# A change to a kernel

A Trainium2 kernel in raw Bass. Each change is traced through the code before it is run; then its result is given, and at the end why.

## The inputs

From the reference program:

~~~python
kernel_name = 'mk_adaln_d1_jaxref_r8_50d014'
~~~

The reference program's inputs, by name, type and shape:

~~~text
L0_attn_X: float32 [1, 1024, 256]
L0_attn_W_in: float32 [768, 256]
L0_attn_b_in: float32 [768]
L0_attn_W_out: float32 [256, 256]
L0_attn_b_out: float32 [256]
L0_ffn_w1: float32 [704, 256]
L0_ffn_w2: float32 [704, 256]
L0_ffn_w3: float32 [256, 704]
L0_c: float32 [1, 256]
L0_wmod: float32 [256, 1536]
~~~

## The kernel

This version passes the check below. Parts that the changes do not touch are left out, as marked.

~~~python
from contextlib import ExitStack
import numpy as np
import concourse.bass as bass
from concourse import mybir
F32 = mybir.dt.float32
F32R = mybir.dt.float32r
ALU = mybir.AluOpType
ACT = mybir.ActivationFunctionType
P = 128
S, D = 1024, 256
TILES = S // P
KC = D // P
ROT = D // 2
HALF = ROT // 2
HID = 704
FULL = HID // P
REST = HID - FULL * P
HC = FULL + 1
NH = 2
PAIRS = TILES // 2
N = S // NH
KEEP_WARM = 4
WARM_UP = 11
EPS = 1e-5
MIN_NORM = 1e-12
QUANT_EPS = 1e-8
MIN_GATE = 0.25
SA, CA, GA, SB, CB, GB = range(6)
def adaln_block(nc, x_in, w_in_t, b_in, b_q_cols, w_out_t, b_out_cols, w1_t, w2_t, w3_t, c_cols, wmod,
# ... lines 30 to 32 left out
    with ctx:
        def sb(name, shape, dt=F32):
            return ctx.enter_context(nc.sbuf_tensor(name, shape, dt))
        def early_sb(name, shape, dt=F32):
            return early.enter_context(nc.sbuf_tensor(name, shape, dt))
        def sem(name):
            return ctx.enter_context(nc.semaphore(name))
# ... lines 40 to 51 left out
        silu_c = sb("silu_c", [P, KC])
        mod = sb("mod", [P, 6, KC])
        scale1 = sb("scale1", [P, KC])
        scale2 = sb("scale2", [P, KC])
# ... lines 56 to 99 left out
        wa = early_sb("wa", [P, KC, D])
        qc = early_sb("qc", [P, 2, N])
        qx = early_sb("qx", [P, 2, N])
        q = early_sb("q", [P, KC, S])
        early.close()
        sig = sb("sig", [P, 3, N])
        hid = sb("hid", [P, 3, N])
        hid_hi = sb("hid_hi", [P, HC, S], F32R)
        hid_lo = sb("hid_lo", [P, FULL, S], F32R)
        bank = [ctx.enter_context(nc.psum_tensor(f"bank{i}", [P, 512], F32)) for i in range(8)]
        misc = bank[7]
        MOD0, G0, GB_ROW = 0, 32, D
        kv_bank = [bank[(4, 5, 0, 1)[t % 4]] for t in range(TILES)]
        q_bank = [(bank[2], bank[3]), (bank[4], bank[5])]
        y_bank = [bank[0], bank[1], bank[6], bank[2]]
        turn_bank = [[bank[i] for i in (0, 1, 2, 3)], [bank[i] for i in (3, 0, 1, 0)]]
        up_bank = [(bank[4], bank[5]), (bank[6], bank[7]), (bank[2], bank[3])]
        down_bank = [bank[i] for i in (0, 1, 4, 5, 6, 7, 2, 3)]
        x_loaded = [sem(f"x_loaded{i}") for i in range(3)]
        c_loaded, ident_loaded, bcol_loaded, brow_loaded = (
            sem("c_loaded"), sem("ident_loaded"), sem("bcol_loaded"), sem("brow_loaded"))
        wm_a_loaded, wm_ga_loaded, wm_b_loaded = sem("wm_a_loaded"), sem("wm_ga_loaded"), sem("wm_b_loaded")
        w_kv_loaded, w_q_loaded, w_out_loaded = sem("w_kv_loaded"), sem("w_q_loaded"), sem("w_out_loaded")
        ropek_loaded, ropeq_loaded = [sem("cosk_loaded"), sem("sink_loaded")], [sem("cosq_loaded"), sem("sinq_loaded")]
        ffn_loaded = [sem("w1_loaded"), sem("w2_loaded"), sem("w3_loaded")]
        out_stored = sem("out_stored")
        brow_zeroed, exponent_set, ones_set = sem("brow_zeroed"), sem("exponent_set"), sem("ones_set")
        sig_c_ready, silu_ready = sem("sig_c_ready"), sem("silu_ready")
        mod_summed, mod_a_ready, mod_ga_ready, mod_b_ready = (
            sem("mod_summed"), sem("mod_a_ready"), sem("mod_ga_ready"), sem("mod_b_ready"))
        gate_parts, gate_sized, gate_ready, shift_ready, rows_src_ready = (
            sem("gate_parts"), sem("gate_sized"), sem("gate_ready"), sem("shift_ready"), sem("rows_src_ready"))
        rows_spread, rows_ready = sem("rows_spread"), sem("rows_ready")
        stats_ready, aggr_ready, var_ready, rstd_ready, norm_ready = (
            sem("stats_ready"), sem("aggr_ready"), sem("var_ready"), sem("rstd_ready"), sem("norm_ready"))
        xn_ready, turned, hm_ready, hm_hi_ready, hm_lo_ready = (
            sem("xn_ready"), sem("turned"), sem("hm_ready"), sem("hm_hi_ready"), sem("hm_lo_ready"))
        w_hi_ready, w_lo_ready, brow_hi_ready, brow_lo_ready = (
            sem("w_hi_ready"), sem("w_lo_ready"), sem("brow_hi_ready"), sem("brow_lo_ready"))
        kv_done, kv_in_ready, squares_done = sem("kv_done"), sem("kv_in_ready"), sem("squares_done")
        rope_k_parts, rope_k_ready, kv_pass_ready, kv_rot_ready = (
            sem("rope_k_parts"), sem("rope_k_ready"), sem("kv_pass_ready"), sem("kv_rot_ready"))
        ssq_min_ready, rnorm_ready = sem("ssq_min_ready"), sem("rnorm_ready")
        a_summed, a_ready, wa_ready = sem("a_summed"), sem("a_ready"), sem("wa_ready")
        q_rot_done, q_pass_done, q_crossed, qc_ready, qs_ready, q_rot_ready, q_pass_ready = (
            sem("q_rot_done"), sem("q_pass_done"), sem("q_crossed"), sem("qc_ready"), sem("qs_ready"),
            sem("q_rot_ready"), sem("q_pass_ready"))
        res_scaled, res_added, res_ready, y_done, x1_ready = (
            sem("res_scaled"), sem("res_added"), sem("res_ready"), sem("y_done"), sem("x1_ready"))
        abs_done, gamma_summed, thr_ready, sign_ready = (
            sem("abs_done"), sem("gamma_summed"), sem("thr_ready"), sem("sign_ready"))
        w1_below_ready, w2_below_ready, w3_below_ready = (
            sem("w1_below_ready"), sem("w2_below_ready"), sem("w3_below_ready"))
        quant_ready = sem("quant_ready")
        up_done, sig_ready, hid_ready, hid_hi_ready, hid_lo_ready = (
            sem("up_done"), sem("sig_ready"), sem("hid_ready"), sem("hid_hi_ready"), sem("hid_lo_ready"))
        down_done, ffn_scaled, out_ready = sem("down_done"), sem("ffn_scaled"), sem("out_ready")
        ORDER = [(h, j) for h in range(NH) for j in range(HC)]
        def cols(h):
            return slice(h * N, (h + 1) * N)
        def pair_cols(i):
            return slice(2 * i * P, 2 * (i + 1) * P)
        def below(i):
            buf, (_, k, n) = (below_a, below_b, below_a)[i], (w1, w2, w3)[i].shape
            return buf[:, 0:k * n].rearrange("p (k n) -> p k n", n=n)
        def unit_rows(j):
            return slice(0, P if j < FULL else REST)
        block = ctx.enter_context(nc.Block())
        @block.sync
        def _(sp):
            xv = x_in.rearrange("(p t) d -> p t d", t=TILES)
            wv = w_in_t.rearrange("(k p) n -> p k n", p=P)
            wmv = wmod.rearrange("(k p) n -> p k n", p=P)
            sp.dma_start(x[:, 0:2, :], xv[:, 0:2, :]).then_inc(x_loaded[0], 16)
            sp.dma_start(wm[:, :, 0:GA * D], wmv[:, :, 0:GA * D]).then_inc(wm_a_loaded, 16)
            sp.dma_start(x[:, 2:4, :], xv[:, 2:4, :]).then_inc(x_loaded[1], 16)
            sp.dma_start(w_in[:, :, 0:2 * D], wv[:, :, 0:2 * D]).then_inc(w_kv_loaded, 16)
            sp.dma_start(x[:, 4:8, :], xv[:, 4:8, :]).then_inc(x_loaded[2], 16)
            sp.dma_start(wm[:, :, GA * D:SB * D], wmv[:, :, GA * D:SB * D]).then_inc(wm_ga_loaded, 16)
            sp.dma_start(w1[:, :, :], w1_t.rearrange("(k p) n -> p k n", p=P)).then_inc(ffn_loaded[0], 16)
            sp.dma_start(cosk[:, :, :], cos_tok.rearrange("(p t) d -> p t d", t=TILES)).then_inc(ropek_loaded[0], 16)
            sp.dma_start(sink[:, :, :, :], sin_tok.rearrange("(p t) (a d) -> p t a d", t=TILES, a=2)
                         ).then_inc(ropek_loaded[1], 16)
            sp.dma_start(w_in[:, :, 2 * D:], wv[:, :, 2 * D:]).then_inc(w_q_loaded, 16)
            sp.dma_start(w2[:, :, :], w2_t.rearrange("(k p) n -> p k n", p=P)).then_inc(ffn_loaded[1], 16)
            sp.dma_start(cosq[:, :], cos_feat).then_inc(ropeq_loaded[0], 16)
            sp.dma_start(sinq[:, :], sin_feat).then_inc(ropeq_loaded[1], 16)
            sp.dma_start(w_out[:, :, :], w_out_t.rearrange("(k p) n -> p k n", p=P)).then_inc(w_out_loaded, 16)
            sp.dma_start(wm[:, :, SB * D:], wmv[:, :, SB * D:]).then_inc(wm_b_loaded, 16)
            sp.dma_start(w3[:, 0:FULL, :], w3_t[0:FULL * P, :].rearrange("(k p) n -> p k n", p=P)
                         ).then_inc(ffn_loaded[2], 16)
            for r in (0, REST):
                sp.dma_start(w3[r:r + REST, FULL, :], w3_t[FULL * P:, :]).then_inc(ffn_loaded[2], 16)
            ov = out.rearrange("(p t) d -> p t d", t=TILES)
            stores = [(0, 2), (2, 4), (4, 6), (6, 7), (7, 8)]
            for t0, t1 in stores:
                sp.wait_ge(out_ready, t1)
                sp.dma_start(ov[:, t0:t1, :], x[:, t0:t1, :]).then_inc(out_stored, 16)
            sp.wait_ge(out_stored, 16 * len(stores))
        @block.scalar
        def _(act):
# ... lines 201 to 206 left out
            for r in (0, 32):
                act.dma_start(brow[r:r + 1, :], b_in[:, 0:2 * D]).then_inc(brow_loaded, 16)
            act.dma_start(bq[:, :], b_q_cols).then_inc(bcol_loaded, 16)
            act.dma_start(bo[:, :], b_out_cols).then_inc(bcol_loaded, 16)
            def modulate(layer, i):
                n = layer * PAIRS + i
                act.wait_ge(turned, n + 1)
                shift_c, scale_c = (SA, scale1) if layer == 0 else (SB, scale2)
                if layer == 1:
                    act.wait_ge(hm_lo_ready, PAIRS)
                for k in range(KC):
                    nc.scalar.activation(hm[:, k, pair_cols(i)], turn_bank[layer][i][:, k * 2 * P:(k + 1) * 2 * P],
                                         ACT.Identity, bias=mod[:, shift_c, k:k + 1], scale=scale_c[:, k:k + 1]
                                         ).then_inc(hm_ready, 1)
            def norm_apply(layer, i):
                src = (x, x1)[layer]
                act.wait_ge(norm_ready, layer * PAIRS + i + 1)
                if layer == 1:
                    act.wait_ge(res_scaled, i + 1)
                    act.wait_ge(xn_ready, TILES + 2 * i)
                for t in (2 * i, 2 * i + 1):
                    nc.scalar.activation(xn[:, t, :], src[:, t, :], ACT.Identity, bias=neg_mean_rstd[:, layer, t:t + 1],
                                         scale=rstd[:, layer, t:t + 1]).then_inc(xn_ready, 1)
            act.wait_ge(w_kv_loaded, 16)
            nc.scalar.activation(w_hi[:, :, 0:2 * D], w_in[:, :, 0:2 * D], ACT.Identity).then_inc(w_hi_ready, 1)
            act.wait_ge(brow_loaded, 32)
            nc.scalar.activation(brow_r[:, :], brow[:, :], ACT.Identity).then_inc(brow_hi_ready, 1)
            act.wait_ge(mod_a_ready, 2)
            modulate(0, 0)
            modulate(0, 1)
            def spread_rows(i, src, r):
                act.wait_ge(rows_spread, i)
                nc.scalar.activation(rows[:, r, :], src, ACT.Identity).then_inc(rows_ready, 1)
            def abs_sums(i):
                act.wait_ge(ffn_loaded[i], 48 if i == 2 else 16)
                if i < 2:
                    parts = [(slice(0, P), slice(0, KC))]
                else:
                    act.wait_ge(w_lo_ready, 2)
                    parts = [(slice(0, P), slice(0, FULL)), (slice(0, REST), slice(FULL, HC))]
                for m, (rows_, chunks) in enumerate(parts):
                    magnitudes = below(i) if i < 2 else w_in[:, :, :].rearrange("p k (h n) -> p (k h) n", n=D)
                    nc.scalar.activation(magnitudes[rows_, chunks, :], (w1, w2, w3)[i][rows_, chunks, :], ACT.Abs,
                                         accum_out=abs_sum[rows_, i + m:i + m + 1]).then_inc(abs_done, 1)
            abs_sums(0)
            norm_apply(0, 2)
            norm_apply(0, 3)
            modulate(0, 2)
            for t in range(TILES):
                act.wait_ge(kv_done, t + 1)
                nc.scalar.activation(kv_in[:, t, :], kv_bank[t][:, :], ACT.Identity).then_inc(kv_in_ready, 1)
                act.wait_ge(kv_in_ready, t + 1)
                if t > 0:
                    act.wait_ge(squares_done, t)
                nc.scalar.activation(sq_junk[:, :], kv_in[:, t, 0:D], ACT.Square,
                                     accum_out=ssq[:, t:t + 1]).then_inc(squares_done, 1)
                if t == 1:
                    modulate(0, 3)
                if t == 3:
                    for r in range(2):
# ... lines 267 to 271 left out
            def q_pass(h):
                act.wait_ge(q_pass_done, h + 1)
                act.wait_ge(bcol_loaded, 32)
                nc.scalar.activation(q[:, 1, cols(h)], q_bank[h][1][:, :], ACT.Identity, bias=bq[:, 1:2]
                                     ).then_inc(q_pass_ready, 1)
            def q_cross(h):
                act.wait_ge(q_rot_done, h + 1)
                act.wait_ge(bcol_loaded, 32)
                for a0, b0 in ((HALF, 0), (0, HALF)):
                    nc.scalar.activation(qx[b0:b0 + HALF, h, :], q_bank[h][0][a0:a0 + HALF, :], ACT.Identity,
                                         bias=bq[a0:a0 + HALF, 0:1]).then_inc(q_crossed, 1)
            q_cross(0)
            act.wait_ge(thr_ready, 4)
            act.wait_ge(abs_done, 2)
            nc.scalar.activation(below(1), w2[:, :, :], ACT.Sign, bias=nthr[:, 1:2], scale=-1.0).then_inc(sign_ready, 1)
            q_pass(0)
            q_cross(1)
            act.wait_ge(sign_ready, 1)
            nc.scalar.activation(below(1), below(1), ACT.Relu).then_inc(w2_below_ready, 1)
            q_pass(1)
            abs_sums(2)
            norm_apply(1, 0)
            act.wait_ge(mod_b_ready, 2)
            modulate(1, 0)
            modulate(1, 1)
            spread_rows(3, misc[:, GB_ROW:GB_ROW + D], 3)
            norm_apply(1, 2)
            def hid_hi_part(n):
                h, j = ORDER[n]
                r = unit_rows(j)
                act.wait_ge(hid_ready, n + 1)
                nc.scalar.activation(hid_hi[r, j, cols(h)], hid[r, n % 3, :], ACT.Identity).then_inc(hid_hi_ready, 1)
            for n, (h, j) in enumerate(ORDER):
                r = unit_rows(j)
                act.wait_ge(up_done, n + 1)
                if n >= 3:
                    act.wait_ge(hid_ready, n - 2)
                nc.scalar.activation(sig[r, n % 3, :], up_bank[n % 3][0][r, :], ACT.Sigmoid).then_inc(sig_ready, 1)
                if n == 0:
                    norm_apply(1, 3)
                if n >= 1:
                    hid_hi_part(n - 1)
                if n in (1, 2):
                    modulate(1, n + 1)
            hid_hi_part(len(ORDER) - 1)
        @block.vector
        def _(dve):
            nc.vector.memset(brow[:, :], 0.0).then_inc(brow_zeroed, 1)
            def norm_stats(layer, i):
                src = (x, x1)[layer]
                n = layer * TILES + 2 * i
                for t in (2 * i, 2 * i + 1):
                    nc.vector.bn_stats(stats[:, layer, t, :], src[:, t, :]).then_inc(stats_ready, 1)
                for m, t in enumerate((2 * i, 2 * i + 1)):
                    dve.wait_ge(stats_ready, n + m + 1)
                    nc.vector.bn_aggr(meanvar[:, layer, t, :], stats[:, layer, t, :]).then_inc(aggr_ready, 1)
                dve.wait_ge(aggr_ready, n + 2)
                nc.vector.tensor_scalar(var_eps[:, layer, 2 * i:2 * i + 2], meanvar[:, layer, 2 * i:2 * i + 2, 1],
                                        EPS, None, ALU.add).then_inc(var_ready, 1)
                nc.vector.tensor_scalar(neg_mean[:, layer, 2 * i:2 * i + 2], meanvar[:, layer, 2 * i:2 * i + 2, 0],
                                        -1.0, None, ALU.mult).then_inc(var_ready, 1)
            def norm_apply(layer, i):
                dve.wait_ge(rstd_ready, layer * PAIRS + i + 1)
                if layer == 1:
                    dve.wait_ge(res_scaled, i + 1)
                    dve.wait_ge(xn_ready, TILES + 2 * i)
                for t in (2 * i, 2 * i + 1):
                    nc.vector.tensor_scalar(xn[:, t, :], (x, x1)[layer][:, t, :], meanvar[:, layer, t, 0:1],
                                            rstd[:, layer, t:t + 1], ALU.subtract, ALU.mult).then_inc(xn_ready, 1)
            def split_hm(layer, i):
                n = layer * PAIRS + i + 1
                cs = pair_cols(i)
                dve.wait_ge(hm_ready, KC * n)
                nc.vector.tensor_copy(hm_hi[:, :, cs], hm[:, :, cs]).then_inc(hm_hi_ready, 1)
                dve.wait_ge(hm_hi_ready, n)
                nc.vector.tensor_tensor(hm_lo[:, :, cs], hm[:, :, cs], hm_hi[:, :, cs].bitcast(F32), ALU.subtract
                                        ).then_inc(hm_lo_ready, 1)
            def gate(n, v, r):
                g, s = mod[:, v, :], n
                nc.vector.tensor_scalar(gate_sign[:, s, :], g, 0.0, 2.0, ALU.is_ge, ALU.mult).then_inc(gate_parts, 1)
                nc.vector.tensor_scalar(gate_neg[:, s, :], g, -1.0, MIN_GATE, ALU.mult, ALU.max
                                        ).then_inc(gate_parts, 1)
                dve.wait_ge(gate_parts, 2 * n + 2)
                nc.vector.tensor_tensor(gate_size[:, s, :], gate_neg[:, s, :], g, ALU.max).then_inc(gate_sized, 1)
                dve.wait_ge(gate_sized, n + 1)
                nc.vector.scalar_tensor_tensor(rows_src[:, r, :], gate_sign[:, s, :], -1.0, gate_size[:, s, :],
                                               ALU.add, ALU.mult).then_inc(gate_ready, 1)
            def threshold(i):
                dve.wait_ge(gamma_summed, i + 1)
                for dst, sign in ((thr, 1), (nthr, -1)):
                    nc.vector.tensor_scalar(dst[:, i:i + 1], misc[:, G0 + i:G0 + i + 1], sign * 0.5 / (HID * D),
                                            sign * 0.5 * QUANT_EPS, ALU.mult, ALU.add).then_inc(thr_ready, 1)
            def misc_cols(v0, v1):
                return misc[:, MOD0 + v0 * KC:MOD0 + v1 * KC]
            dve.wait_ge(x_loaded[0], 16)
            norm_stats(0, 0)
            dve.wait_ge(sig_c_ready, 1)
            nc.vector.tensor_tensor(silu_c[:, :], c[:, :], sig_c[:, :], ALU.mult).then_inc(silu_ready, 1)
            norm_apply(0, 0)
            dve.wait_ge(x_loaded[1], 16)
            norm_stats(0, 1)
            dve.wait_ge(mod_summed, 1)
            nc.vector.tensor_scalar(scale1[:, :], misc_cols(CA, GA), 1.0, None, ALU.add).then_inc(mod_a_ready, 1)
            nc.vector.tensor_copy(mod[:, SA, :], misc_cols(SA, CA)).then_inc(mod_a_ready, 1)
            norm_apply(0, 1)
            split_hm(0, 0)
            dve.wait_ge(x_loaded[2], 16)
# ... lines 379 to 381 left out
            threshold(0)
            dve.wait_ge(mod_summed, 2)
            nc.vector.tensor_copy(mod[:, GA, :], misc_cols(GA, SB)).then_inc(mod_ga_ready, 1)
            dve.wait_ge(bcol_loaded, 32)
            dve.wait_ge(mod_a_ready, 2)
            nc.vector.tensor_tensor(shift[:, :], mod[:, SA, :], bo[:, :], ALU.add).then_inc(shift_ready, 1)
            dve.wait_ge(mod_ga_ready, 1)
            gate(0, GA, 2)
            dve.wait_ge(gate_ready, 1)
# ... lines 391 to 395 left out
            def quantise(i, k0, k1):
                w = (w1, w2, w3)[i]
                dst = w3q[:, k0:k1, :] if i == 2 else w12q[:, k0:k1, i * HID:(i + 1) * HID]
                dve.wait_ge(thr_ready, 2 * i + 2)
                dve.wait_ge((w1_below_ready, w2_below_ready, w3_below_ready)[i], 1)
                nc.vector.scalar_tensor_tensor(dst, w[:, k0:k1, :], thr[:, i:i + 1], below(i)[:, k0:k1, :],
                                               ALU.is_gt, ALU.subtract).then_inc(quant_ready, 1)
# ... lines 403 to 418 left out
            def norm_guard(i):
                dve.wait_ge(squares_done, 2 * i + 2)
                nc.vector.tensor_scalar(ssq_min[:, 2 * i:2 * i + 2], ssq[:, 2 * i:2 * i + 2], MIN_NORM * MIN_NORM,
                                        None, ALU.max).then_inc(ssq_min_ready, 1)
            def times_v(i):
                s = slice(2 * i % 4, 2 * i % 4 + 2)
                dve.wait_ge(rope_k_ready, i + 1)
                nc.vector.tensor_tensor(kv[:, 2 * i:2 * i + 2, 0:ROT],
                                        kr[:, s, :, :].rearrange("p t a d -> p t (a d)"),
                                        kv_in[:, 2 * i:2 * i + 2, D:D + ROT], ALU.mult).then_inc(kv_rot_ready, 1)
# ... lines 429 to 441 left out
            norm_guard(2)
            times_v(2)
            threshold(1)
            rope_k(3)
            norm_guard(3)
            def q_cos(h):
                dve.wait_ge(q_crossed, 2 * h + 2)
                nc.vector.scalar_tensor_tensor(qc[:, h, :], q_bank[h][0][:, :], bq[:, 0:1], cosq[:, cols(h)],
                                               ALU.add, ALU.mult).then_inc(qc_ready, 1)
            def q_sin(h):
                nc.vector.tensor_tensor(qx[:, h, :], qx[:, h, :], sinq[:, cols(h)], ALU.mult).then_inc(qs_ready, 1)
            for r in ropeq_loaded:
                dve.wait_ge(r, 16)
            q_cos(0)
            times_v(3)
            q_sin(0)
            dve.wait_ge(a_summed, PAIRS)
            nc.vector.tensor_copy(a[:, :], bank[6][:, 0:KC]).then_inc(a_ready, 1)
            dve.wait_ge(a_ready, 1)
            dve.wait_ge(w_out_loaded, 16)
            dve.wait_ge(rows_ready, 3)
            for k in range(KC):
                nc.vector.scalar_tensor_tensor(wa[:, k, :], w_out[:, k, :], a[:, k:k + 1], rows[:, 2, :],
                                               ALU.mult, ALU.mult).then_inc(wa_ready, 1)
            dve.wait_ge(mod_summed, 3)
            nc.vector.tensor_copy(mod[:, SB:, :].rearrange("p v k -> p (v k)"), misc_cols(SB, 6)
                                  ).then_inc(mod_b_ready, 1)
            nc.vector.tensor_scalar(scale2[:, :], misc_cols(CB, GB), 1.0, None, ALU.add).then_inc(mod_b_ready, 1)
            q_cos(1)
            q_sin(1)
            quantise(1, 0, 1)
            def add_y(i):
                dve.wait_ge(y_done, i + 1)
                dve.wait_ge(res_ready, i + 1)
                pair = x1[:, 2 * i:2 * i + 2, :].rearrange("p t d -> p (t d)")
                nc.vector.tensor_tensor(pair, y_bank[i][:, :], pair, ALU.add).then_inc(x1_ready, 1)
                dve.wait_ge(x1_ready, i + 1)
            add_y(0)
            norm_stats(1, 0)
            add_y(1)
            norm_stats(1, 1)
            dve.wait_ge(mod_b_ready, 1)
            gate(1, GB, 3)
            threshold(2)
            quantise(1, 1, 2)
            norm_apply(1, 1)
            split_hm(1, 0)
            add_y(2)
            norm_stats(1, 2)
            split_hm(1, 1)
            add_y(3)
            norm_stats(1, 3)
            def product(n):
                h, j = ORDER[n]
                first, second = up_bank[n % 3]
                r = unit_rows(j)
                dve.wait_ge(sig_ready, n + 1)
                if n >= 3:
                    dve.wait_ge(hid_lo_ready, n - 2)
                    dve.wait_ge(hid_hi_ready, n - 2)
                src = second[:, :] if j < FULL else first[REST:P, :]
                nc.vector.tensor_tensor(hid[r, n % 3, :], src, sig[r, n % 3, :], ALU.mult).then_inc(hid_ready, 1)
            def hid_lo_part(n):
                h, j = ORDER[n]
                r = unit_rows(j)
                dve.wait_ge(hid_hi_ready, n + 1)
                lo = hid_lo[:, j, cols(h)] if j < FULL else hid_hi[REST:P, FULL, cols(h)]
                nc.vector.tensor_tensor(lo, hid[r, n % 3, :], hid_hi[r, j, cols(h)].bitcast(F32),
                                        ALU.subtract).then_inc(hid_lo_ready, 1)
            for n in range(len(ORDER)):
                product(n)
                if n >= 1:
                    hid_lo_part(n - 1)
                if n in (1, 2):
                    split_hm(1, n + 1)
                if n == 6:
                    quantise(2, 0, HC)
            hid_lo_part(len(ORDER) - 1)
            dve.wait_ge(rows_ready, 4)
            for t in range(TILES):
                dve.wait_ge(down_done, t + 1)
                nc.vector.tensor_tensor(x[:, t, :], down_bank[t][:, 0:D], rows[:, 3, :], ALU.mult
                                        ).then_inc(ffn_scaled, 1)
                dve.wait_ge(ffn_scaled, t + 1)
                nc.vector.tensor_tensor(x[:, t, :], x[:, t, :], x1[:, t, :], ALU.add).then_inc(out_ready, 1)
        @block.gpsimd
        def _(pool):
            nc.gpsimd.memset(minus_half[:, :], -0.5).then_inc(exponent_set, 1)
            nc.gpsimd.memset(ones[:, :], 1.0).then_inc(ones_set, 1)
            nc.gpsimd.memset(ones_r[:, :].bitcast(F32), 1.0).then_inc(ones_set, 1)
            def inv_std(layer, i):
                pool.wait_ge(var_ready, 2 * (layer * PAIRS + i + 1))
                pair = slice(2 * i, 2 * i + 2)
                nc.gpsimd.tensor_tensor(rstd[:, layer, pair], var_eps[:, layer, pair], minus_half[:, :], ALU.pow
                                        ).then_inc(rstd_ready, 1)
                pool.wait_ge(rstd_ready, layer * PAIRS + i + 1)
                nc.gpsimd.tensor_tensor(neg_mean_rstd[:, layer, pair], neg_mean[:, layer, pair], rstd[:, layer, pair],
                                        ALU.mult).then_inc(norm_ready, 1)
            pool.wait_ge(exponent_set, 1)
            inv_std(0, 0)
            inv_std(0, 1)
            def w_lo_part(n, cs):
                pool.wait_ge(w_hi_ready, n)
                nc.gpsimd.tensor_tensor(w_lo[:, :, cs], w_in[:, :, cs], w_hi[:, :, cs].bitcast(F32), ALU.subtract
                                        ).then_inc(w_lo_ready, 1)
            w_lo_part(1, slice(0, 2 * D))
            pool.wait_ge(brow_hi_ready, 1)
            pool.wait_ge(w_lo_ready, 1)
            nc.gpsimd.tensor_tensor(brow_r[32:33, :], brow[32:33, :], brow_r[32:33, :].bitcast(F32), ALU.subtract
                                    ).then_inc(brow_lo_ready, 1)
            pool.wait_ge(brow_lo_ready, 1)
            inv_std(0, 2)
            inv_std(0, 3)
            def residual(i, *steps):
                ts = slice(2 * i, 2 * i + 2)
                def row(r):
                    return rows[:, r, :].unsqueeze(1).to_broadcast([P, 2, D])
                if 0 in steps:
                    if i == 0:
                        pool.wait_ge(rows_ready, 2)
                    pool.wait_ge(xn_ready, 2 * i + 2)
                    nc.gpsimd.tensor_tensor(x1[:, ts, :], xn[:, ts, :], row(0), ALU.mult).then_inc(res_scaled, 1)
                if 1 in steps:
                    pool.wait_ge(res_scaled, i + 1)
                    nc.gpsimd.tensor_tensor(x1[:, ts, :], x1[:, ts, :], x[:, ts, :], ALU.add).then_inc(res_added, 1)
                if 2 in steps:
                    pool.wait_ge(res_added, i + 1)
                    nc.gpsimd.tensor_tensor(x1[:, ts, :], x1[:, ts, :], row(1), ALU.add).then_inc(res_ready, 1)
            def rope_k_sum(i):
                s = slice(2 * i % 4, 2 * i % 4 + 2)
                pool.wait_ge(rope_k_parts, 3 * (i + 1))
                if i >= 2:
                    pool.wait_ge(kv_rot_ready, i - 1)
                nc.gpsimd.tensor_tensor(kr[:, s, :, :], kc[:, s, :, :], ks[:, s, :, :], ALU.add).then_inc(rope_k_ready, 1)
            def inv_norm(i):
                pool.wait_ge(ssq_min_ready, i + 1)
                nc.gpsimd.tensor_tensor(rnorm[:, 2 * i:2 * i + 2], ssq_min[:, 2 * i:2 * i + 2],
                                        minus_half[:, :], ALU.pow).then_inc(rnorm_ready, 1)
            def q_sum(h):
                pool.wait_ge(qc_ready, h + 1)
                pool.wait_ge(qs_ready, h + 1)
                nc.gpsimd.tensor_tensor(q[:, 0, cols(h)], qc[:, h, :], qx[:, h, :], ALU.add).then_inc(q_rot_ready, 1)
            def flags_below(i):
                pool.wait_ge(thr_ready, 2 * i + 2)
                nc.gpsimd.tensor_scalar(below(i), (w1, w2, w3)[i][:, :, :], nthr[:, i:i + 1], None, ALU.is_lt
                                        ).then_inc((w1_below_ready, w2_below_ready, w3_below_ready)[i], 1)
            pool.wait_ge(abs_done, 1)
            flags_below(0)
            rope_k_sum(0)
            inv_norm(0)
            w_lo_part(2, slice(2 * D, 3 * D))
            residual(0, 0)
            rope_k_sum(1)
            inv_norm(1)
            residual(0, 1)
            rope_k_sum(2)
            inv_norm(2)
            residual(0, 2)
            rope_k_sum(3)
            inv_norm(3)
            residual(1, 0, 1)
            q_sum(0)
            residual(1, 2)
            q_sum(1)
            residual(2, 0)
            inv_std(1, 0)
            residual(2, 1)
            inv_std(1, 1)
            residual(2, 2)
            residual(3, 0, 1, 2)
            inv_std(1, 2)
            inv_std(1, 3)
            pool.wait_ge(quant_ready, KC)
            flags_below(2)
        @block.tensor
        def _(pe):
            def mod_columns(v0, v1, signal=True):
                for m in range(v0 * KC, v1 * KC):
                    for k in range(KC):
                        last = nc.tensor.matmul(misc[:, MOD0 + m:MOD0 + m + 1], wm[:, k, m * P:(m + 1) * P],
                                                silu_c[:, k:k + 1], start=(k == 0), stop=(k == KC - 1))
                if signal:
                    last.then_inc(mod_summed, 1)
            def turn(layer, i, first=False):
                if first:
                    pe.wait_ge(ident_loaded, 16)
                pe.wait_ge(xn_ready, layer * TILES + 2 * i + 2)
                for k in range(KC):
                    for e in range(2):
                        at = (k * 2 + e) * P
                        last = nc.tensor.transpose(turn_bank[layer][i][:, at:at + P],
                                                   xn[:, 2 * i + e, k * P:(k + 1) * P], ident[:, :])
                last.then_inc(turned, 1)
            def kv_tiles(*tiles):
                def term(t, x_part, w_part, first=False):
                    for k in range(KC):
                        nc.tensor.matmul(kv_bank[t][:, :], x_part[:, k, t * P:(t + 1) * P], w_part[:, k, 0:2 * D],
                                         start=(first and k == 0), stop=False)
                for t in tiles:
                    if t in (2, 3):
                        pe.wait_ge(hm_ready, KC * (t - 1))
                    if t >= 4:
                        pe.wait_ge(kv_in_ready, t - 3)
                    pe.wait_ge(hm_hi_ready, t // 2 + 1)
                    pe.wait_ge(w_hi_ready, 1)
                    term(t, hm_hi, w_hi, first=True)
                for t in tiles:
                    pe.wait_ge(hm_lo_ready, t // 2 + 1)
                    term(t, hm_lo, w_hi)
                for t in tiles:
                    pe.wait_ge(w_lo_ready, 1)
                    term(t, hm_hi, w_lo)
                    pe.wait_ge(brow_lo_ready, 1)
                    nc.tensor.matmul(kv_bank[t][:, :], ones_r[:, 0:P], brow_r[:, :], start=False, stop=True
                                     ).then_inc(kv_done, 1)
            def spread(dst, r):
                for k in range(KC):
                    last = nc.tensor.transpose(dst[:, k * P:(k + 1) * P],
                                               rows_src[:, r, k:k + 1].to_broadcast([P, P]), ident[:, :])
                return last
            def gamma(i):
                pe.wait_ge(abs_done, i + 1)
                if i > 0:
                    pe.wait_ge(thr_ready, 2 * i)
                g = misc[:, G0 + i:G0 + i + 1]
                if i < 2:
                    nc.tensor.matmul(g, ones[:, :], abs_sum[:, i:i + 1], start=True, stop=True).then_inc(gamma_summed, 1)
                else:
                    pe.wait_ge(abs_done, 4)
                    nc.tensor.matmul(g, ones[:, :], abs_sum[:, 2:3], start=True, stop=False)
                    nc.tensor.matmul(g, ones[0:REST, :], abs_sum[0:REST, 3:4], start=False, stop=True
                                     ).then_inc(gamma_summed, 1)
            def a_pair(i):
                if i == 0:
                    pe.wait_ge(rows_ready, 2)
                pe.wait_ge(kv_rot_ready, i + 1)
                pe.wait_ge(kv_pass_ready, i + 1)
                pe.wait_ge(rnorm_ready, i + 1)
                for t in (2 * i, 2 * i + 1):
                    for m in range(KC):
                        last = nc.tensor.matmul(bank[6][:, m:m + 1], kv[:, t, m * P:(m + 1) * P], rnorm[:, t:t + 1],
                                                start=(t == 0 and m == 0), stop=(t == TILES - 1 and m == KC - 1))
                last.then_inc(a_summed, 1)
            def keep_warm(dst, n):
                for _ in range(n):
                    nc.tensor.matmul(dst[:, :], ones_r[:, 0:P], ones_r[:, :], start=True, stop=True)
            pe.wait_ge(ones_set, 2)
            keep_warm(bank[6], WARM_UP)
            turn(0, 0, first=True)
            pe.wait_ge(silu_ready, 1)
            pe.wait_ge(wm_a_loaded, 16)
            mod_columns(SA, GA)
            keep_warm(bank[6], KEEP_WARM)
            turn(0, 1)
            kv_tiles(0, 1)
            pe.wait_ge(wm_ga_loaded, 16)
            pe.wait_ge(mod_a_ready, 2)
            mod_columns(GA, SB)
            gamma(0)
            turn(0, 2)
# ... lines 702 to 706 left out
            kv_tiles(3)
            kv_tiles(4)
            pe.wait_ge(hm_ready, KC * PAIRS)
            spread(bank[3][:, 0:D], 2).then_inc(rows_spread, 1)
            kv_tiles(5)
            kv_tiles(6)
            kv_tiles(7)
            a_pair(0)
            a_pair(1)
            def q_part(h, m, done):
                cs = slice(2 * D + m * P, 2 * D + (m + 1) * P)
                terms = [(w_hi, hm_hi), (w_hi, hm_lo), (w_lo, hm_hi)]
                for i, (w, t) in enumerate(terms):
                    if i == 2:
                        pe.wait_ge(w_lo_ready, 2)
                    for k in range(KC):
                        last = nc.tensor.matmul(q_bank[h][m][:, :], w[:, k, cs], t[:, k, cols(h)],
                                                start=(i == 0 and k == 0), stop=(i == 2 and k == KC - 1))
                last.then_inc(done, 1)
            pe.wait_ge(w_hi_ready, 2)
            q_part(0, 0, q_rot_done)
            gamma(1)
            a_pair(2)
            pe.wait_ge(rows_ready, 3)
            q_part(0, 1, q_pass_done)
            pe.wait_ge(kv_in_ready, 6)
            q_part(1, 0, q_rot_done)
            pe.wait_ge(wm_b_loaded, 16)
            pe.wait_ge(thr_ready, 4)
            mod_columns(SB, GB, False)
            a_pair(3)
            mod_columns(GB, 6)
            q_part(1, 1, q_pass_done)
            def y_pair(i):
                if i < 2:
                    pe.wait_ge(kv_in_ready, TILES)
                if i == 3:
                    pe.wait_ge(qc_ready, 1)
                pe.wait_ge(q_rot_ready, i // 2 + 1)
                pe.wait_ge(q_pass_ready, i // 2 + 1)
                for e in range(2):
                    for k in range(KC):
                        t = 2 * i + e
                        last = nc.tensor.matmul(y_bank[i][:, e * D:(e + 1) * D], q[:, k, t * P:(t + 1) * P],
                                                wa[:, k, :], start=(k == 0), stop=(k == KC - 1))
                last.then_inc(y_done, 1)
            pe.wait_ge(wa_ready, KC)
            for i in range(3):
                y_pair(i)
            pe.wait_ge(mod_b_ready, 2)
            gamma(2)
            turn(1, 0)
            y_pair(3)
            pe.wait_ge(x1_ready, 1)
            turn(1, 1)
            pe.wait_ge(gate_ready, 2)
            pe.wait_ge(thr_ready, 6)
            spread(misc[:, GB_ROW:GB_ROW + D], 3).then_inc(rows_spread, 1)
            def up(n, cs):
                h, j = ORDER[n]
                if n >= 3:
                    pe.wait_ge(hid_ready, n - 2)
                if n == 2:
                    pe.wait_ge(x1_ready, 4)
                    pe.wait_ge(hm_ready, KC * (PAIRS + 1))
                c0 = (j * P, (FULL + 1 + j) * P)
                for m in range(2 if j < FULL else 1):
                    for i, t in enumerate((hm_hi, hm_lo)):
                        for k in range(KC):
                            last = nc.tensor.matmul(up_bank[n % 3][m][:, cs], w12q[:, k, c0[m]:c0[m] + P],
                                                    t[:, k, h * N + cs.start:h * N + cs.stop], start=(i == 0 and k == 0),
                                                    stop=(i == 1 and k == KC - 1))
                return last
            pe.wait_ge(quant_ready, 2 * KC)
            pe.wait_ge(hm_lo_ready, PAIRS + 1)
            pe.wait_ge(qc_ready, 2)
            up(0, slice(0, 2 * P))
            pe.wait_ge(rows_ready, 4)
# ... lines 785 to 802 left out
            for t in range(TILES):
# ... lines 804 to 809 left out
                for j in range(HC):
                    n = HC * (t // (TILES // NH)) + j + 1
                    pe.wait_ge(hid_hi_ready, n)
                    if j == FULL:
                        pe.wait_ge(hid_lo_ready, n)
                    last = nc.tensor.matmul(down_bank[t][:, 0:D], hid_hi[:, j, t * P:(t + 1) * P], w3q[:, j, :],
                                            start=(j == 0), stop=(j == FULL))
                    if j < FULL:
                        pe.wait_ge(hid_lo_ready, n)
                        nc.tensor.matmul(down_bank[t][:, 0:D], hid_lo[:, j, t * P:(t + 1) * P], w3q[:, j, :],
                                         start=False, stop=False)
                last.then_inc(down_done, 1)
def rope_tables():
    inv_freq = (np.float32(1.0) / np.float32(10000.0) ** (np.arange(0, ROT, 2, dtype=np.float32) / np.float32(ROT)))
    freqs = np.arange(S, dtype=np.float32)[:, None] * inv_freq.astype(np.float32)[None, :]
    return np.cos(freqs).astype(np.float32), np.sin(freqs).astype(np.float32)
def kernel(**inputs):
# ... lines 827 to 853 left out
    arrays = {n: np.ascontiguousarray(v) for n, v in arrays.items()}
    nc = bacc.Bacc("TRN2", target_bir_lowering=False, num_devices=1)
    args = [nc.dram_tensor(n, v.shape, mybir.dt.from_np(v.dtype), kind="ExternalInput").ap()
            for n, v in arrays.items()]
    out = nc.dram_tensor("out", (S, D), F32, kind="ExternalOutput").ap()
# ... lines 859 to 862 left out
~~~

## The check

Each version is built for the chip and then run in the instruction-level simulator with its race detector on. The run must end, and the outputs must be finite and agree with the reference within bounds. A version can fail by a data race, a semaphore race, a deadlock, NaN or inf, wrong values, a read of memory that it has not written, or a refusal by the build. The simulator fills memory that was never written with NaN and refuses most reads of bytes that still belong to an earlier tile. The race detector takes semaphore waits and drains, with what follows from them, as order. Queue order serves between TensorE's matmuls and transposes, except in the row-tile case below; on another engine it does not order a compute instruction's write after an earlier compute instruction's read, whatever the distance. It also counts as data races, when nothing orders them, two engines on one PSUM bank and 32-partition quadrant, reads included; two matmuls from different row tiles of one tiling mode into one bank and quadrant; and two Pool instructions in which different Q7 cores both read or both write the same 16 partitions, the cores being counted from each operand's start partition. A wait on an engine's compute instruction covers its earlier compute instructions. Most reads of SBUF or PSUM bytes last written under another tensor's name are refused, padding included.

## Change 1, to the kernel above

~~~diff
--- before.py
+++ after.py
@@ -125,8 +125,8 @@
         out_stored = sem("out_stored")
         brow_zeroed, exponent_set, ones_set = sem("brow_zeroed"), sem("exponent_set"), sem("ones_set")
         sig_c_ready, silu_ready = sem("sig_c_ready"), sem("silu_ready")
-        mod_summed, mod_a_ready, mod_ga_ready, mod_b_ready = (
-            sem("mod_summed"), sem("mod_a_ready"), sem("mod_ga_ready"), sem("mod_b_ready"))
+        mod_summed, mod_a_ready, mod_ga_ready, mod_b_ready, mod_gb_ready = (
+            sem("mod_summed"), sem("mod_a_ready"), sem("mod_ga_ready"), sem("mod_b_ready"), sem("mod_gb_ready"))
         gate_parts, gate_sized, gate_ready, shift_ready, rows_src_ready = (
             sem("gate_parts"), sem("gate_sized"), sem("gate_ready"), sem("shift_ready"), sem("rows_src_ready"))
         rows_spread, rows_ready = sem("rows_spread"), sem("rows_ready")
@@ -143,7 +143,7 @@
         a_summed, a_ready, wa_ready = sem("a_summed"), sem("a_ready"), sem("wa_ready")
         q_rot_done, q_pass_done, q_crossed, qc_ready, qs_ready, q_rot_ready, q_pass_ready = (
             sem("q_rot_done"), sem("q_pass_done"), sem("q_crossed"), sem("qc_ready"), sem("qs_ready"),
-            sem("q_rot_ready"), sem("q_pass_ready"))
+            [sem("q_rot_ready0"), sem("q_rot_ready1")], sem("q_pass_ready"))
         res_scaled, res_added, res_ready, y_done, x1_ready = (
             sem("res_scaled"), sem("res_added"), sem("res_ready"), sem("y_done"), sem("x1_ready"))
         abs_done, gamma_summed, thr_ready, sign_ready = (
@@ -229,10 +229,10 @@
                                          scale=rstd[:, layer, t:t + 1]).then_inc(xn_ready, 1)
             act.wait_ge(w_kv_loaded, 16)
             nc.scalar.activation(w_hi[:, :, 0:2 * D], w_in[:, :, 0:2 * D], ACT.Identity).then_inc(w_hi_ready, 1)
+            act.wait_ge(mod_a_ready, 2)
+            modulate(0, 0)
             act.wait_ge(brow_loaded, 32)
             nc.scalar.activation(brow_r[:, :], brow[:, :], ACT.Identity).then_inc(brow_hi_ready, 1)
-            act.wait_ge(mod_a_ready, 2)
-            modulate(0, 0)
             modulate(0, 1)
             def spread_rows(i, src, r):
                 act.wait_ge(rows_spread, i)
@@ -307,8 +307,6 @@
                 if n >= 3:
                     act.wait_ge(hid_ready, n - 2)
                 nc.scalar.activation(sig[r, n % 3, :], up_bank[n % 3][0][r, :], ACT.Sigmoid).then_inc(sig_ready, 1)
-                if n == 0:
-                    norm_apply(1, 3)
                 if n >= 1:
                     hid_hi_part(n - 1)
                 if n in (1, 2):
@@ -464,11 +462,13 @@
                 nc.vector.scalar_tensor_tensor(wa[:, k, :], w_out[:, k, :], a[:, k:k + 1], rows[:, 2, :],
                                                ALU.mult, ALU.mult).then_inc(wa_ready, 1)
             dve.wait_ge(mod_summed, 3)
-            nc.vector.tensor_copy(mod[:, SB:, :].rearrange("p v k -> p (v k)"), misc_cols(SB, 6)
-                                  ).then_inc(mod_b_ready, 1)
+            nc.vector.tensor_copy(mod[:, SB, :], misc_cols(SB, CB)).then_inc(mod_b_ready, 1)
             nc.vector.tensor_scalar(scale2[:, :], misc_cols(CB, GB), 1.0, None, ALU.add).then_inc(mod_b_ready, 1)
             q_cos(1)
             q_sin(1)
+            dve.wait_ge(qc_ready, 2)
+            dve.wait_ge(qs_ready, 2)
+            nc.vector.tensor_tensor(q[:, 0, cols(1)], qc[:, 1, :], qx[:, 1, :], ALU.add).then_inc(q_rot_ready[1], 1)
             quantise(1, 0, 1)
             def add_y(i):
                 dve.wait_ge(y_done, i + 1)
@@ -480,7 +480,9 @@
             norm_stats(1, 0)
             add_y(1)
             norm_stats(1, 1)
-            dve.wait_ge(mod_b_ready, 1)
+            dve.wait_ge(mod_summed, 4)
+            nc.vector.tensor_copy(mod[:, GB, :], misc_cols(GB, 6)).then_inc(mod_gb_ready, 1)
+            dve.wait_ge(mod_gb_ready, 1)
             gate(1, GB, 3)
             threshold(2)
             quantise(1, 1, 2)
@@ -510,6 +512,8 @@
                                         ALU.subtract).then_inc(hid_lo_ready, 1)
             for n in range(len(ORDER)):
                 product(n)
+                if n == 0:
+                    norm_apply(1, 3)
                 if n >= 1:
                     hid_lo_part(n - 1)
                 if n in (1, 2):
@@ -577,10 +581,6 @@
                 pool.wait_ge(ssq_min_ready, i + 1)
                 nc.gpsimd.tensor_tensor(rnorm[:, 2 * i:2 * i + 2], ssq_min[:, 2 * i:2 * i + 2],
                                         minus_half[:, :], ALU.pow).then_inc(rnorm_ready, 1)
-            def q_sum(h):
-                pool.wait_ge(qc_ready, h + 1)
-                pool.wait_ge(qs_ready, h + 1)
-                nc.gpsimd.tensor_tensor(q[:, 0, cols(h)], qc[:, h, :], qx[:, h, :], ALU.add).then_inc(q_rot_ready, 1)
             def flags_below(i):
                 pool.wait_ge(thr_ready, 2 * i + 2)
                 nc.gpsimd.tensor_scalar(below(i), (w1, w2, w3)[i][:, :, :], nthr[:, i:i + 1], None, ALU.is_lt
@@ -600,28 +600,27 @@
             rope_k_sum(3)
             inv_norm(3)
             residual(1, 0, 1)
-            q_sum(0)
+            pool.wait_ge(qc_ready, 1)
+            pool.wait_ge(qs_ready, 1)
+            nc.gpsimd.tensor_tensor(q[:, 0, cols(0)], qc[:, 0, :], qx[:, 0, :], ALU.add).then_inc(q_rot_ready[0], 1)
             residual(1, 2)
-            q_sum(1)
-            residual(2, 0)
+            residual(2, 0, 1, 2)
             inv_std(1, 0)
-            residual(2, 1)
+            residual(3, 0)
             inv_std(1, 1)
-            residual(2, 2)
-            residual(3, 0, 1, 2)
+            residual(3, 1, 2)
             inv_std(1, 2)
             inv_std(1, 3)
             pool.wait_ge(quant_ready, KC)
             flags_below(2)
         @block.tensor
         def _(pe):
-            def mod_columns(v0, v1, signal=True):
+            def mod_columns(v0, v1):
                 for m in range(v0 * KC, v1 * KC):
                     for k in range(KC):
                         last = nc.tensor.matmul(misc[:, MOD0 + m:MOD0 + m + 1], wm[:, k, m * P:(m + 1) * P],
                                                 silu_c[:, k:k + 1], start=(k == 0), stop=(k == KC - 1))
-                if signal:
-                    last.then_inc(mod_summed, 1)
+                last.then_inc(mod_summed, 1)
             def turn(layer, i, first=False):
                 if first:
                     pe.wait_ge(ident_loaded, 16)
@@ -729,20 +728,19 @@
             a_pair(2)
             pe.wait_ge(rows_ready, 3)
             q_part(0, 1, q_pass_done)
+            pe.wait_ge(wm_b_loaded, 16)
+            pe.wait_ge(thr_ready, 4)
+            mod_columns(SB, GB)
             pe.wait_ge(kv_in_ready, 6)
             q_part(1, 0, q_rot_done)
-            pe.wait_ge(wm_b_loaded, 16)
-            pe.wait_ge(thr_ready, 4)
-            mod_columns(SB, GB, False)
             a_pair(3)
-            mod_columns(GB, 6)
             q_part(1, 1, q_pass_done)
             def y_pair(i):
                 if i < 2:
                     pe.wait_ge(kv_in_ready, TILES)
                 if i == 3:
                     pe.wait_ge(qc_ready, 1)
-                pe.wait_ge(q_rot_ready, i // 2 + 1)
+                pe.wait_ge(q_rot_ready[i // 2], 1)
                 pe.wait_ge(q_pass_ready, i // 2 + 1)
                 for e in range(2):
                     for k in range(KC):
@@ -754,6 +752,7 @@
             for i in range(3):
                 y_pair(i)
             pe.wait_ge(mod_b_ready, 2)
+            mod_columns(GB, 6)
             gamma(2)
             turn(1, 0)
             y_pair(3)
~~~

### Trace

1. Hunks in order.
- New semaphore `mod_gb_ready`; `q_rot_ready` becomes a list of two.
- ScalarE: `modulate(0, 0)` moves ahead of the `brow_r` copy (`hm`, bank 0, `mod_a_ready`).
- ScalarE loses `norm_apply(1, 3)` (`xn`, `xn_ready`, waits on `norm_ready`, `res_scaled`).
- VectorE: the copy out of `misc` (bank 7) shrinks to SB; still two `mod_b_ready` increments.
- VectorE takes the h=1 sum into `q[:, 0, cols(1)]`, signalling `q_rot_ready[1]`.
- VectorE: new copy of the GB columns after `mod_summed` 4.
- VectorE gains `norm_apply(1, 3)` after `product(0)`.
- Pool: `q_sum` removed, h=0 inlined; `residual` and `inv_std` reordered.
- PE: `mod_columns` always signals; `mod_columns(SB, GB)` moves before `q_part(1, 0)`; `mod_columns(GB, 6)` moves just before `gamma(2)`; `y_pair` waits on `q_rot_ready[i // 2]`.

2. `mod_summed` counts: (SA,GA) gives 1, (GA,SB) 2, (SB,GB) 3, (GB,6) 4. All increments come from PE. `misc_cols(SB, CB)` is columns 6:8, `misc_cols(CB, GB)` 8:10, both written by `mod_columns(3, 5)`, m = 6..9. `misc_cols(GB, 6)` is 10:12, written at count 4. Shapes are [128, 2] on both sides; a VectorE read of PSUM is legal.

3. Does the earlier `mod_columns(SB, GB)` collide in bank 7? It keeps `pe.wait_ge(thr_ready, 4)`, which covers `threshold(1)` and earlier VectorE reads of `misc`. No printed ScalarE line before it reads `misc`. The VectorE reads at count 3 are then followed by the next PE write to bank 7, `mod_columns(GB, 6)`, behind `pe.wait_ge(mod_b_ready, 2)`. Both sides are ordered.

4. The new GB copy against `gamma(2)`. PE order:
`pe.wait_ge(mod_b_ready, 2)`, `mod_columns(GB, 6)` (increments `mod_summed` to 4), `gamma(2)`.
`gamma(2)` waits `abs_done` 3, `thr_ready` 4, `abs_done` 4, then issues two matmuls into `misc[:, 34:35]`, bank 7, all 128 partitions.
VectorE: `dve.wait_ge(mod_summed, 4)`, then `tensor_copy(mod[:, GB, :], misc_cols(GB, 6))` reads bank 7, columns 10:12, all partitions.
- Is the copy ordered before the `gamma(2)` matmuls? `thr_ready` 4 comes from `threshold(1)`, far earlier on VectorE than the copy. `abs_done` 4 comes from ScalarE `abs_sums(2)`, whose waits are `ffn_loaded[2]` and `w_lo_ready`; the ScalarE waits before it reach VectorE only up to `thr_ready` 4. `mod_b_ready` 2 precedes the copy. PE never waits on `mod_gb_ready`.
- Is the copy ordered after them? From `add_y(0)` on, VectorE's waits before the copy are `mod_summed` 4 (the matmul before `gamma(2)`), `y_done` 2 (earlier on PE), `res_ready` 2, and its own counters. `dve.wait_ge(gamma_summed, 3)` sits in `threshold(2)`, after the copy and after `gate(1, GB, 3)`.
- In the passing code the GB columns left PSUM under `mod_b_ready`, which PE awaited before `gamma(2)`; that edge no longer covers them.
The Trainium skill, "PSUM — Partial Sum Buffer", states that two engines on one bank and quadrant collide even at disjoint columns. The check counts that pair as a data race. The PE write at column 34 and the VectorE read at columns 10:12 have no order in either direction, on any schedule.

5. Values there are not the issue: `start=True` in `gamma(2)` clears written-bits of bank 7, and the same page says the data stays, so columns 10:12 would hold their sums. The later `spread(misc[:, GB_ROW:...], 3)` waits `gate_ready` 2 and `thr_ready` 6, which follow the copy.

6. Does anything stop the run before step 4? PE to `mod_columns(GB, 6)` needs `wa_ready` 2, `q_rot_ready[0]`, `q_rot_ready[1]` (for `y_pair(2)`), `mod_b_ready` 2. VectorE produces `wa`, the SB copy, `q_cos(1)`, `q_sin(1)` and the h=1 sum before `add_y(0)`. `q_cos(1)` needs `q_crossed` 4, from `q_cross(1)`, needing `q_rot_done` 2, from `q_part(1, 0)`, which PE issues before `a_pair(3)`. `add_y(0)` and `add_y(1)` need `res_ready` 1 and 2, which Pool gives without anything later than `qs_ready` 1. No cycle: the racing pair is reached.

7. Moved h=1 sum. `qc_ready` 2 and `qs_ready` 2 are VectorE's own increments, waited on before the read of `qc[:, 1, :]` and `qx[:, 1, :]`. Both inputs start at partition 0. The write covers `q[:, 0, 512:1024]`; Pool writes `q[:, 0, 0:512]`, ScalarE `q[:, 1, ...]`. `y_pair` 0,1 read tokens 0:512 under `q_rot_ready[0]`, pairs 2,3 read 512:1024 under `q_rot_ready[1]`. Each semaphore has one increment, so each wait has one meaning.

8. ScalarE swap. `modulate(0, 0)` needs `mod_a_ready` 2 and `turned` 1; PE reaches `turn(0, 0)` and `mod_columns(SA, GA)` without `brow`. `kv_tiles(0, 1)` needs `brow_lo_ready`, from Pool after `brow_hi_ready`, which ScalarE gives right after `modulate(0, 0)`. `modulate(0, 1)` stays behind the same `mod_a_ready` wait. The zeroing wait for `brow` is in left-out lines.

9. Pool reorder. `residual(2, 0, 1, 2)` waits `xn_ready` 6 and its own counters: `res_scaled` 3, `res_added` 3. `inv_std(1, 0)` waits `var_ready` 10, from `norm_stats(1, 0)` after `add_y(0)`. `residual(3, 0)` brings `res_scaled` to 4; `inv_std(1, 1)` waits `var_ready` 12, given before VectorE's `mod_summed` 4 wait. `residual(3, 1, 2)` gives `res_ready` 4 for `add_y(3)`. The counters rise in index order as before. Is `pool.wait_ge(xn_ready, 8)` now late enough to be ambiguous? It follows `inv_std(1, 0)`, and ScalarE `norm_apply(1, 0)` may add 9 and 10, but those follow its own wait for 8. The passing code placed this wait later still, and each increment past 8 remains behind a wait for 8.

10. `norm_apply(1, 3)` on VectorE. Waits: `rstd_ready` 8 (Pool `inv_std(1, 3)`, which waits `var_ready` 16 and so covers `meanvar`), `res_scaled` 4 (Pool's read of `xn[:, 6:8]`), `xn_ready` 14. Increments: 9–10 ScalarE, 11–12 VectorE after 10, 13–14 ScalarE after 12, 15–16 VectorE after 14. The chain is strict. `x1[:, 6:8]` was awaited in `add_y(3)`. ScalarE runs `norm_apply(1, 2)` before the sigmoid loop, so 14 arrives. The removed ScalarE waits (`norm_ready` 8, `res_scaled` 4, `xn_ready` 14) guarded only that block among printed lines. The PE lines that issue `turn(1, 3)` are left out; VectorE emits 15–16 after `product(0)`, which needs `sig_ready` 1 as the ScalarE version did.

11. Weighing. Steps 2, 3 and 5 to 10 close on quoted waits, and no build limit is touched by two more semaphores. Step 4 stands: the `gamma(2)` matmuls into bank 7 and the VectorE copy of `misc_cols(GB, 6)` are unordered whatever the schedule, and step 6 shows both are reached. The forecast is a data race, reported as a PSUM bank conflict on bank 7.

Verdict before the run: it fails with a data race (chance of passing: 4 in 100).

### Result

The version failed with a data race.

~~~text
PsumBankConflict: PSUM bank conflict (core 0): DVE READ(bank7) and the earlier PE WRITE(bank7) both use PSUM bank 7, partitions 0-31, and nothing orders them: the earlier instruction is PE instruction #172 and engine DVE is only synchronized with PE instructions through #171.
Prior Instruction I-999 :  PE Matmult wait:S[abs_done]>=4 out=[dt.float32@bank7_set+34:[[512, 128], [1, 1]]] in=[dt.float32@abs_sum_set+2:[[4, 128], [1, 1]], dt.float32@ones_set:[[128, 128], [1, 128]]] start_tensor_calc=True stop_tensor_calc=False tile_size=(128, 128) tile_position=(0, 0) 
Current Instruction I-464 : DVE TensorCopy wait:S[mod_summed]>=4 out=[dt.float32@mod_set+10:[[12, 128], [1, 2]]] in=[dt.float32@bank7_set+10:[[512, 128], [1, 2]]]  update:S[mod_gb_ready]++1
~~~

## Trying a fix

Step 4 found this. I-999 is the first `gamma(2)` matmul, writing `bank7` at +34; I-464 is VectorE's copy from +10 under `mod_summed` 4, synchronised only through PE #171, not #172. PE needs `mod_gb_ready` 1 before `gamma(2)`; the copy stays where the change put it.

~~~diff
--- before.py
+++ after.py
@@ -754,4 +754,5 @@
             pe.wait_ge(mod_b_ready, 2)
             mod_columns(GB, 6)
+            pe.wait_ge(mod_gb_ready, 1)
             gamma(2)
             turn(1, 0)
~~~

The single `mod_gb_ready` increment completes the VectorE read, so `gamma(2)` now follows it. The new risk is a deadlock: before the copy VectorE needs `y_done` 2, `res_ready` 2 and `mod_summed` 4, all given without anything PE issues after the new wait. Pool reaches `residual(1, 2)` before `inv_std(1, 0)`. What remains is a second fault hidden by the first, for example around the moved `norm_apply(1, 3)`, where left-out lines matter; a pass is much likelier. Chance of passing: 89 in 100.

The patched version passed the check.

The run confirms that the wait closes the reported pair and that no deadlock or hidden fault follows in the simulator; the patched version was not run on a chip. It cures the fault: VectorE's read now ends before PE writes the bank again. In queue order the wait also holds `turn(1, 0)`, which writes bank 3, behind that copy. "PE needs `mod_gb_ready` 1" is too strong: `gamma(2)` between `pe.wait_ge(mod_b_ready, 2)` and `mod_columns(GB, 6)` would let count 4 cover it.

## Why change 1 failed

The rule is in the check and in the Trainium skill, "PSUM — Partial Sum Buffer": two engines on one bank and quadrant must be ordered, even at disjoint columns.

Before the change the GB columns were copied under `mod_b_ready`, and `pe.wait_ge(mod_b_ready, 2)` held `gamma(2)` until that copy had finished.

On a chip harm comes when the two accesses overlap in time: the page reports `PSUM_COLLISION` and mostly wrong data for a colliding reader, less for footprints smaller than a whole bank.

The trace in hindsight. Step 4 decided it, naming the pair that the run reported.

Two side remarks are false. Step 4: ScalarE's waits "reach VectorE only up to `thr_ready` 4"; `q_pass(1)` waits `q_pass_done` 2, which follows `a_pair(3)` and its wait on `kv_rot_ready` 4, raised by `times_v(3)` after `threshold(1)`. That still precedes the copy. Step 10: "needs `sig_ready` 1 as the ScalarE version did"; that version stood behind `act.wait_ge(up_done, n + 1)` and had no wait on `sig_ready`.

Steps 3 (ScalarE's earlier reads), 8 (`brow` zeroing) and 10 (`turn(1, 3)`) rested on left-out lines. The patched version keeps those edits and passes, which settles them for the simulator only.

To carry over. When a PSUM read moves to a new semaphore count, list the other engines' accesses to the same bank and quadrant, at any column, above all the matmuls that follow the signalling one, and check that each is ordered before the read or after it, directly or through other waits.
